# A change to a kernel

A Trainium2 kernel in raw Bass. Each change is traced through the code before it is run; then its result is given, and at the end why.

## The inputs

From the reference program:

~~~python
kernel_name = 'mk_adj_ffn_d1_adj_r2_c386f8'
~~~

The reference program's inputs, by name, type and shape:

~~~text
x: float32 [64, 128, 128]
adj: int32 [64, 128, 128]
L0_gnn_weight: float32 [3, 128, 128]
L0_gnn_w_ih: float32 [384, 128]
L0_gnn_w_hh: float32 [384, 128]
L0_gnn_b_ih: float32 [384]
L0_gnn_b_hh: float32 [384]
L0_ffn_W1: float32 [128, 512]
L0_ffn_b1: float32 [512]
L0_ffn_Wg: float32 [512, 8]
L0_ffn_bg: float32 [8]
L0_ffn_Wd: float32 [8, 512, 128]
L0_ffn_bd: float32 [8, 128]
~~~

## The kernel

This version passes the check below. Parts that the changes do not touch are left out, as marked.

~~~python
import concourse.bass as bass
from concourse import mybir
from contextlib import ExitStack
fp32 = mybir.dt.float32
f32r = mybir.dt.float32r
bf16 = mybir.dt.bfloat16
i32 = mybir.dt.int32
u32 = mybir.dt.uint32
ALU = mybir.AluOpType
ACT = mybir.ActivationFunctionType
AX = mybir.AxisListType
P = 128
GR = 4
NT = GR * P
LAYERS = 3
QUAD = 4
UNITS = QUAD * LAYERS
def build(nc, x, adj, W, w_ih, w_hh, b_ih, b_hh, W1, b1, Wg, bg, Wd, bd, out):
    GRAPHS = x.shape[0]
    GROUPS = GRAPHS // GR
    QUADS = GROUPS // QUAD
    TOK = GRAPHS * P
    HID = W1.shape[1]
    KC = HID // P
    CT = P // KC
    E = Wd.shape[0]
    EPS = 1e-5
    REGION = TOK + P
    ROW = P + 4
    MEAN, RSTD, PROB, TOKEN = P, P + 1, P + 2, P + 3
# ... lines 31 to 34 left out
    EARLY = 9
# ... lines 36 to 39 left out
    sorted_rows = nc.dram_tensor("sorted_rows", ((E + 1) * REGION, ROW), fp32).ap()
    ctx = ExitStack()
    with ctx:
        def sb(name, shape, dt=fp32):
            return ctx.enter_context(nc.sbuf_tensor(name, shape, dt))
# ... lines 45 to 51 stand in the diff
        wT = sb("wT", [P, 6, P])
        whh_hi, whh_lo = sb("whh_hi", [P, 3 * P], f32r), sb("whh_lo", [P, 3 * P], f32r)
        wf_hi, wf_lo = sb("wf_hi", [P, LAYERS, 3 * P], f32r), sb("wf_lo", [P, LAYERS, 3 * P], f32r)
        w1raw = sb("w1raw", [P, HID])
        w1_hi, w1_lo = sb("w1_hi", [P, HID], f32r), sb("w1_lo", [P, HID], f32r)
        b1c = sb("b1c", [P, KC])
# ... lines 58 to 61 left out
        bi, bh = sb("bi", [P, 3]), sb("bh", [P, 3])
        bsum = sb("bsum", [P, 3])
        xrow = sb("xrow", [P, GRAPHS, ROW])
        xres = xrow[:, :, 0:P]
        adj_i = sb("adj_i", [P, GRAPHS, P], i32)
        A = sb("A", [P, QUAD, NT], f32r)
        hT = sb("hT", [P, QUAD, NT])
        hT_hi, hT_lo = sb("hT_hi", [P, QUAD, NT], f32r), sb("hT_lo", [P, QUAD, NT], f32r)
        hn_hi, hn_lo = sb("hn_hi", [P, 2, NT], f32r), sb("hn_lo", [P, 2, NT], f32r)
        ag_hi, ag_lo = sb("ag_hi", [P, 2, NT], f32r), sb("ag_lo", [P, 2, NT], f32r)
        r_sb, cand = sb("r_sb", [P, 2, NT]), sb("cand", [P, 2, NT])
        n_sb, diff = sb("n_sb", [P, 2, NT]), sb("diff", [P, 2, NT])
        z_sb = sb("z_sb", [P, QUAD, NT])
        xn = sb("xn", [P, QUAD, NT])
        stats = sb("stats", [P, QUAD, GR, 6])
        mv = sb("mv", [P, QUAD, GR, 2])
        ids = sb("ids", [P, GRAPHS], i32)
        lgT = sb("lgT", [P, NT])
        pick = sb("pick", [P, E])
# ... lines 81 to 88 stand in the diff
        ecap = sb("ecap", [P, E])
        base = sb("base", [P, E])
        iot = sb("iot", [P, GR * E], i32)
        ecap_i = sb("ecap_i", [P, E], i32)
        tri_i = sb("tri_i", [P, E, E], i32)
        tri = sb("tri", [P, E, E])
        slot_i, slot = sb("slot_i", [P, 1], i32), sb("slot", [P, 1])
# ... lines 96 to 108 left out
        HT = adj_f[:, 0:2 * KC * NT].rearrange("p (b k n) -> p b k n", b=2, k=KC)
# ... lines 110 to 114 left out
        bank = [ctx.enter_context(nc.psum_tensor(f"bank{i}", [P, NT], fp32)) for i in range(8)]
        pR, pZ, pGH, pGI, pAG, pT, pF, pX = bank
        w_in = sem("w_in")
        ffn_in = sem("ffn_in")
        padded = sem("padded")
        b_in = sem("b_in")
        data_in = sem("data_in")
        passed = sem("passed")
        c_id, c_msk, c_gp, c_dv = sem("c_id"), sem("c_msk"), sem("c_gp"), sem("c_dv")
        wt_ps, wt_sb, wf_ps = sem("wt_ps"), sem("wt_sb"), sem("wf_ps")
        whi_done, wlo_done = sem("whi_done"), sem("wlo_done")
        w1_hi_done, w1_lo_done = sem("w1_hi_done"), sem("w1_lo_done")
        hh_ps, r_ps, z_ps, in_ps, ag_ps, t_ps, f_ps = (
            sem(n) for n in ("hh_ps", "r_ps", "z_ps", "in_ps", "ag_ps", "t_ps", "f_ps"))
        aghi_ok, r_ok, z_ok, n_ok, hnhi_ok, hthi_ok, h0_ok, h0hi_ok, x0hi_ok = (
            sem(n) for n in ("aghi_ok", "r_ok", "z_ok", "n_ok", "hnhi_ok", "hthi_ok", "h0_ok", "h0hi_ok", "x0hi_ok"))
        aglo_ok, h_ok, hnlo_ok, h0lo_ok, rhn_ok, cand_ok, x1_ok, adj_ok = (
            sem(n) for n in ("aglo_ok", "h_ok", "hnlo_ok", "h0lo_ok", "rhn_ok", "cand_ok", "x1_ok", "adj_ok"))
        bn_ok, mv_ok, var_ok, rstd_ok, xn_ok = (sem(n) for n in ("bn_ok", "mv_ok", "var_ok", "rstd_ok", "xn_ok"))
        diff_ok, zd_ok, htlo_ok, x0lo_ok = (sem(n) for n in ("diff_ok", "zd_ok", "htlo_ok", "x0lo_ok"))
        g_bn, g_mv, g_rstd, g_xn, g_t, g_xhi, g_xlo, g_w1, g_h, g_lg, g_lgT, g_pick = (
            sem("g_" + n) for n in ("bn", "mv", "rstd", "xn", "t", "xhi", "xlo", "w1", "h", "lg", "lgT", "pick"))
        g_dve, g_sh, g_oh, g_th, g_rk, g_prob, g_pos, g_out, g_pdve, g_place, g_base = (
            sem("g_" + n) for n in ("dve", "sh", "oh", "th", "rk", "prob", "pos", "out", "pdve", "place", "base"))
        g_tok, g_nw = sem("g_tok"), sem("g_nw")
        g_early, g_late = g_out, sem("g_out_late")
        tb, t_ch, tab_ps, tab_ok, pad_ok = sem("tb"), sem("t_ch"), sem("tab_ps"), sem("tab_ok"), sem("pad_ok")
        t_made, t_ends, t_zero, t_used, t_late = (sem("t_" + n) for n in ("made", "ends", "zero", "used", "late"))
        e_in, e_xn, e_t, e_xhi, e_xlo, e_w1, e_h, e_y, e_yb, e_yo, e_out = (
            sem("e_" + n) for n in ("in", "xn", "t", "xhi", "xlo", "w1", "h", "y", "yb", "yo", "out"))
# ... lines 145 to 147 left out
        def hold(eng, s, value):
            if not isinstance(value, int) or value > 0:
# ... lines 150 to 177 stand in the diff
            return 0 <= s < n
        FFN_LOADS = 16 * 6
# ... lines 180 to 228 left out
        def _(pool):
# ... lines 230 to 241 left out
            nc.gpsimd.iota(ids[:], [[P, GRAPHS]], base=0, channel_multiplier=1).then_inc(c_gp, 1)
            nc.gpsimd.iota(iot[:], [[0, GR], [-1, E]], base=E, channel_multiplier=0).then_inc(c_gp, 1)
            nc.gpsimd.iota(ecap_i[:], [[1, E]], base=0, channel_multiplier=0).then_inc(c_gp, 1)
            nc.gpsimd.iota(tri_i[:], [[1, E], [-1, E]], base=0, channel_multiplier=0).then_inc(c_gp, 1)
            nc.gpsimd.iota(slot_i[:], [[0, 1]], base=0, channel_multiplier=1).then_inc(c_gp, 1)
            nc.gpsimd.memset(padrow[:, 0:TOKEN], 0.0).then_inc(c_gp, 1)
# ... lines 248 to 287 stand in the diff
                    pool.wait_ge(g_prob, g + 1)
                    pool.wait_ge(g_pos, g + 1)
                    settle(pool)
                    for j in range(GR):
                        nc.gpsimd.indirect_dma_start(
                            out=sorted_rows, out_offset=bass.IndirectOffsetOnAxis(ap=pos[:, g, j:j + 1], axis=0),
                            in_=xrow[:, g * GR + j, :], in_offset=None).then_inc(g_early if g < EARLY else g_late, 16)
            def step(s):
                if inside(s - 1, SGROUPS):
                    b = (s - 1) % 2
                    pool.wait_ge(e_home, s)
                    for j in range(GR):
                        pool.wait_ge(e_yo, (s - 1) * GR + j + 1)
                        settle(pool)
                        nc.gpsimd.indirect_dma_start(
# ... lines 303 to 310 stand in the diff
        @block.tensor
        def _(pe):
# ... lines 313 to 318 left out
            for k, o in ((0, pR), (1, pZ), (2, pGH)):
                for j in range(3):
                    last = nc.tensor.transpose(o[:, j * P:(j + 1) * P], wraw[:, 3 * k + j, :], ident[:])
                last.then_inc(wt_ps, 1)
            pe.wait_ge(wt_sb, 2)
# ... lines 324 to 369 stand in the diff
                if exists(u):
                    if s == -1:
# ... lines 372 to 388 stand in the diff
                    w = slice(k * P, (k + 1) * P)
                    three(HB[k][:], w1_hi[:, w], w1_lo[:, w], hT_hi[:, xb, :], hT_lo[:, xb, :],
# ... lines 391 to 408 stand in the diff
                    hidden(s % 2, (0, 1), g_w1)
                if inside(s - 1, GROUPS):
                    if s == 1:
                        pe.wait_ge(ffn_in, FFN_LOADS)
                    pe.wait_ge(g_h, s * KC)
# ... lines 414 to 449 left out
            def step(s):
                if inside(s, SGROUPS):
                    pe.wait_ge(e_xhi, s + 1)
                    pe.wait_ge(e_xlo, s + 1)
                    if s == 0:
                        pe.wait_ge(g_h, GROUPS * KC)
                    hold(pe, e_h, s * KC)
                    hidden(s % 2, range(KC), e_w1)
                if inside(s + 1, SGROUPS):
                    b = (s + 1) % 2
                    pe.wait_ge(e_xn, (s + 2) * GR)
                    for j in range(GR):
                        last = nc.tensor.transpose(pT[:, j * P:(j + 1) * P], xn[:, b, j * P:(j + 1) * P], ident[:])
                    last.then_inc(e_t, 1)
                if inside(s - 1, SGROUPS):
                    b = (s - 1) % 2
                    o = (pAG, pF)[b]
                    if s - 1 == 0:
                        pe.wait_ge(tab_ok, 1)
                    if s - 1 == 1:
                        pe.wait_ge(g_pos, GROUPS)
                    if s - 1 == EARLY_SG:
                        pe.wait_ge(tab_ok, 2)
                    pe.wait_ge(e_h, s * KC)
                    hold(pe, e_yb, (s - 2) * GR)
                    for j in range(GR):
                        at = pe.value_load(wd_tab[0:1, (s - 1) * GR + j:(s - 1) * GR + j + 1], min_val=0,
                                           max_val=(E - 1) * KC * P)
                        for k in range(KC):
                            last = nc.tensor.matmul(o[:, j * P:(j + 1) * P], HT[:, b, k, j * P:(j + 1) * P],
# ... lines 480 to 487 stand in the diff
                gate_step(s)
            step(-1)
            gate_step(GROUPS)
            step(0)
            step(1)
# ... lines 493 to 498 left out
        def _(act):
# ... lines 500 to 502 left out
            nc.scalar.activation(wT[:, 0:3, :].rearrange("p g e -> p (g e)"), pR[:, 0:3 * P], ACT.Copy).then_inc(wt_sb, 1)
            act.wait_ge(wt_ps, 3)
            nc.scalar.activation(wT[:, 3:6, :].rearrange("p g e -> p (g e)"), pGH[:, 0:3 * P], ACT.Copy).then_inc(wt_sb, 1)
            nc.scalar.activation(whh_hi[:], pZ[:, 0:3 * P], ACT.Copy).then_inc(whi_done, 1)
            for l, o in enumerate((pGI, pAG, pF)):
# ... lines 508 to 558 stand in the diff
                    nc.scalar.activation(lgT[:], pAG[:], ACT.Identity, bias=bg_col[:, 0:1]).then_inc(g_lgT, 1)
                if inside(s - 2, GROUPS):
                    b = (s - 2) % 2
                    act.wait_ge(g_sh, s - 1)
                    hold(act, g_prob, s - 3)
                    nc.scalar.activation(th[:, b, :, :], sh[:, b, :, :], ACT.Tanh, scale=0.5).then_inc(g_th, 1)
                if inside(s, GROUPS):
                    gelus(s % 2, s, (2, 3), g_w1, g_h)
            def step(s):
                if inside(s, SGROUPS):
                    hold(act, e_y, s - 1)
                    gelus(s % 2, s, range(KC), e_w1, e_h)
# ... lines 571 to 578 stand in the diff
            step(0)
            gate_step(GROUPS + 1)
            for s in range(1, SGROUPS):
                step(s)
        @block.vector
        def _(dve):
# ... lines 585 to 608 stand in the diff
                dve.wait_ge(b_in, 32)
                tt(bsum[:], bi[:], bh[:], ALU.add).then_inc(c_dv, 1)
# ... lines 611 to 692 stand in the diff
                if place:
                    dve.wait_ge(g_rk, s - 2)
# ... lines 695 to 701 stand in the diff
                       ALU.subtract).then_inc(g_sh, 1)
                if place:
                    dve.wait_ge(g_place, m + 1)
# ... lines 705 to 711 stand in the diff
                if place:
# ... lines 713 to 719 stand in the diff
                if place:
# ... lines 721 to 755 stand in the diff
                if route:
                    dve.wait_ge(g_pdve, k + 3)
                    red(ssum[:, b, :], ex[:, b, :, :], AX.X, ALU.add).then_inc(g_pdve, 1)
# ... lines 759 to 782 stand in the diff
                dve.wait_ge(tab_ps, nth)
                nc.vector.tensor_copy(tables[:, :, first:first + count],
                                      pX[0:1, P:4 * P].rearrange("o (k p) -> o k p", k=3)[:, :, 0:count]).then_inc(tab_ok, 1)
            def full_blocks():
                tt(nf[:], base[:], ecap[:], ALU.subtract).then_inc(t_ch, 1)
# ... lines 788 to 852 left out
            def step(s):
# ... lines 854 to 863 left out
                if inside(s - 1, SGROUPS):
# ... lines 865 to 877 left out
                    def result(j):
                        dve.wait_ge(e_yb, (s - 1) * GR + j + 1)
                        stt(yo[:, b, j, :], yb[:, b, j, :], rows[:, r, j, PROB:PROB + 1], rows[:, r, j, 0:P],
                            ALU.mult, ALU.add).then_inc(e_yo, 1)
                    product(0)
                    for j in range(1, GR):
# ... lines 884 to 891 stand in the diff
            tabled(0, EARLY_SLOTS, 1)
            for s in range(EARLY + 4, GROUPS - 1):
                gate_step(s)
            step(-2)
            gate_step(GROUPS - 1)
# ... lines 897 to 925 left out
~~~

## The check

Each version is built for the chip and then run in the instruction-level simulator with its race detector on. The run must end, and the outputs must be finite and agree with the reference within bounds. A version can fail by a data race, a semaphore race, a deadlock, NaN or inf, wrong values, a read of memory that it has not written, or a refusal by the build. The simulator fills memory that was never written with NaN and refuses most reads of bytes that still belong to an earlier tile.

## Change 1, to the kernel above

~~~diff
--- before.py
+++ after.py
@@ -45,7 +45,7 @@
         def sem(name):
             return ctx.enter_context(nc.semaphore(name))
         ident = sb("ident", [P, P])
-        half = sb("half", [P, GR])
+        half = sb("half", [P, QUAD * GR])
         before = sb("before", [P, P], bf16)
         ones = sb("ones", [P, P], bf16)
         wraw = sb("wraw", [P, 9, P])
@@ -81,8 +81,7 @@
         sh, mt = (sb(n, [P, 2, GR, E]) for n in ("sh", "mt"))
         oh = sb("oh", [P, 2, GR + 1, E], bf16)
         th, num, den, ex, rk = (sb(n, [P, 2, GR, E]) for n in ("th", "num", "den", "ex", "rk"))
-        nw_v, nw_h, nw_a, nw_y = (sb(n, [P, 4 * GR]) for n in ("nw_v", "nw_h", "nw_a", "nw_y"))
-        nw_i = sb("nw_i", [P, 4 * GR], i32)
+        gstats = sb("gstats", [P, 2, GR, 6])
         mx, mv8, ssum, posf = (sb(n, [P, 2, GR]) for n in ("mx", "mv8", "ssum", "posf"))
         pos = sb("pos", [P, GROUPS, GR], u32)
         rev = sb("rev", [P, GR, E])
@@ -150,28 +149,28 @@
                 eng.wait_ge(s, value)
         def settle(eng):
             eng.sem_inc(passed, 1)
+        UN = UNITS * QUADS
+        KINDS = {"all": (0, 1, 2), "first": (0,), "later": (1, 2), "inner": (0, 1), "last": (2,)}
         def layer(u):
             return (u % UNITS) // QUAD
-        KINDS = {"all": (0, 1, 2), "first": (0,), "later": (1, 2), "inner": (0, 1), "last": (2,)}
-        def made(q, kind, u):
-            n = sum(1 for v in range(u + 1) if layer(v) in KINDS[kind])
-            per = len(KINDS[kind]) * QUAD
-            return n if isinstance(q, int) and q == 0 else q * per + n
-        GATE_AFTER = {3: -6, 4: -5, 5: -4, 6: -3, UNITS - 2: -2, UNITS - 1: -1, UNITS: 0, UNITS + 1: 1}
-        def gnn_steps(eng, step, gate):
-            for s in range(-3, 3):
-                step(0, s, lambda u: u >= 0)
-            with eng.Fori(0, QUADS - 1) as q:
-                for s in range(3, UNITS + 3):
-                    step(q, s, lambda u: True)
-            for s in range(3, UNITS + 3):
-                step(QUADS - 1, s, lambda u: u < UNITS)
-                if s in GATE_AFTER:
-                    gate(GATE_AFTER[s])
+        def exists(u):
+            return 0 <= u < UN
+        def first(u):
+            return exists(u) and layer(u) == 0
+        def made(kind, u):
+            return sum(1 for v in range(u + 1) if layer(v) in KINDS[kind])
+        def group(u):
+            return (u // UNITS) * QUAD + u % QUAD
+        def graph0(u):
+            return group(u) * GR
         def ahead(s):
-            return (3, 2) if s < 3 else (9, 6)
-        def graph0(q, u):
-            return q * (QUAD * GR) + (u // UNITS) * QUAD * GR + (u % QUAD) * GR
+            return (3, 3, 2, 1, 3) if s < 3 else (9, 8, 5, 2, 2)
+        STATS, SCALE, NORMAL, SPLIT, EDGES = range(5)
+        EARLY_STATS = GROUPS - QUAD
+        GATE_STATS = 3 + UNITS
+        def before_gate(g):
+            return GATE_STATS + (g // QUAD) * UNITS + (g % QUAD) * 2
+        FFN_WEIGHTS = UN - 9
         def landed(n, ways):
             return (n // ways + 1) * (GR * 16)
         def inside(s, n):
@@ -248,40 +247,44 @@
             nc.gpsimd.memset(padrow[:, TOKEN:ROW], float(NOBODY)).then_inc(c_gp, 1)
             pool.wait_ge(c_gp, 8)
             nc.gpsimd.memset(used[:, E:E + 1], 0.0).then_inc(t_zero, 1)
-            def step_gnn(q, s, exists):
+            def step_gnn(s):
                 u = s + 1
-                if exists(u) and layer(u) == 0:
-                    hold(pool, x0hi_ok, made(q, "first", u))
-                    settle(pool)
+                if first(u):
+                    hold(pool, x0hi_ok, made("first", u))
                     nc.gpsimd.tensor_tensor(hn_lo[:, u % 2, :], xn[:, u % QUAD, :],
                                             hn_hi[:, u % 2, :].bitcast(fp32), ALU.subtract).then_inc(x0lo_ok, 1)
                 u = s - 1
                 if exists(u):
                     g, b = u % QUAD, u % 2
-                    hold(pool, n_ok, made(q, "all", u))
-                    settle(pool)
+                    hold(pool, n_ok, made("all", u))
                     nc.gpsimd.tensor_tensor(diff[:, b, :], hT[:, g, :], n_sb[:, b, :], ALU.subtract).then_inc(diff_ok, 1)
-                    hold(pool, diff_ok, made(q, "all", u))
-                    settle(pool)
+                    hold(pool, diff_ok, made("all", u))
                     nc.gpsimd.tensor_tensor(diff[:, b, :], z_sb[:, g, :], diff[:, b, :], ALU.mult).then_inc(zd_ok, 1)
+                u = s + ahead(s)[SCALE]
+                if first(u):
+                    var = mv[:, u % QUAD, :, 1]
+                    hold(pool, mv_ok, made("first", u))
+                    nc.gpsimd.tensor_scalar(var, var, EPS, None, ALU.add).then_inc(var_ok, 1)
+                    hold(pool, var_ok, made("first", u))
+                    nc.gpsimd.tensor_tensor(var, var, half[:, 0:GR], ALU.pow).then_inc(rstd_ok, 1)
                 u = s - 2
                 if exists(u) and layer(u) < LAYERS - 1:
                     g = u % QUAD
-                    hold(pool, hthi_ok, made(q, "inner", u))
-                    settle(pool)
+                    hold(pool, hthi_ok, made("inner", u))
                     nc.gpsimd.tensor_tensor(hT_lo[:, g, :], hT[:, g, :], hT_hi[:, g, :].bitcast(fp32),
                                             ALU.subtract).then_inc(htlo_ok, 1)
-                u = s + ahead(s)[0]
-                if exists(u) and layer(u) == 0:
-                    var = mv[:, u % QUAD, :, 1]
-                    hold(pool, mv_ok, made(q, "first", u))
-                    settle(pool)
-                    nc.gpsimd.tensor_scalar(var, var, EPS, None, ALU.add).then_inc(var_ok, 1)
-                    hold(pool, var_ok, made(q, "first", u))
-                    settle(pool)
-                    nc.gpsimd.tensor_tensor(var, var, half[:], ALU.pow).then_inc(rstd_ok, 1)
+                if s in (2 * UNITS, 3 * UNITS, 4 * UNITS):
+                    row_scales(s // UNITS - 2)
+            def row_scales(batch):
+                var = xrow[:, batch * QUAD * GR:(batch + 1) * QUAD * GR, RSTD]
+                pool.wait_ge(g_mv, (batch + 1) * QUAD)
+                nc.gpsimd.tensor_scalar(var, var, EPS, None, ALU.add).then_inc(g_nw, 1)
+                pool.wait_ge(g_nw, batch + 1)
+                nc.gpsimd.tensor_tensor(var, var, half[:], ALU.pow).then_inc(g_rstd, 1)
             def gate_step(s):
                 g = s - 3
+                if s == 8:
+                    row_scales(QUADS - 1)
                 if inside(g, GROUPS):
                     if g == 0:
                         pool.wait_ge(g_tok, 1)
@@ -303,8 +306,9 @@
                             out=h_out, out_offset=bass.IndirectOffsetOnAxis(
                                 ap=home[:, s - 1, j:j + 1], axis=0),
                             in_=yo[:, b, j, :], in_offset=None, bounds_check=TOK - 1, oob_is_err=False).then_inc(e_out[b], 16)
-            gnn_steps(pool, step_gnn, gate_step)
-            for s in range(2, GROUPS + 3):
+            for s in range(-3, UN + 1):
+                step_gnn(s)
+            for s in range(3, GROUPS + 3):
                 gate_step(s)
             for s in range(1, SGROUPS + 1):
                 step(s)
@@ -324,46 +328,48 @@
             for l, o in enumerate((pGI, pAG, pF)):
                 nc.tensor.matmul(o[:, 0:3 * P], wT[:, 3 + l, :], wT[:, 0:3, :].rearrange("p g e -> p (g e)"),
                                  start=True, stop=True).then_inc(wf_ps, 1)
-            def step_gnn(q, s, exists):
+            def step_gnn(s):
                 g, b = s % QUAD, s % 2
                 if exists(s):
                     if layer(s) == 0:
-                        hold(pe, h0hi_ok, made(q, "first", s))
-                        hold(pe, h0lo_ok, made(q, "first", s))
+                        hold(pe, h0hi_ok, made("first", s))
+                        hold(pe, h0lo_ok, made("first", s))
                     else:
-                        hold(pe, hthi_ok, made(q, "inner", s - 4))
-                        hold(pe, htlo_ok, made(q, "inner", s - 4))
+                        hold(pe, hthi_ok, made("inner", s - 4))
+                        hold(pe, htlo_ok, made("inner", s - 4))
                     for k, (o, freed) in enumerate(((pR, r_ok), (pZ, z_ok), (pGH, rhn_ok))):
-                        hold(pe, freed, made(q, "all", s - 1))
+                        hold(pe, freed, made("all", s - 1))
                         w = slice(k * P, (k + 1) * P)
                         last = three(o[:], whh_hi[:, w], whh_lo[:, w], hT_hi[:, g, :], hT_lo[:, g, :],
                                      start=True, stop=(k == 2))
                     last.then_inc(hh_ps, 1)
                 u = s - 3
                 if exists(u) and layer(u) == LAYERS - 1:
-                    hold(pe, h_ok, made(q, "all", u))
-                    if layer(u - 1) == LAYERS - 1:
-                        hold(pe, x1_ok, made(q, "last", u - 1))
+                    hold(pe, h_ok, made("all", u))
+                    hold(pe, x1_ok, made("last", u - 1))
                     for j in range(GR):
                         last = nc.tensor.transpose(pF[:, j * P:(j + 1) * P], hT[:, u % QUAD, j * P:(j + 1) * P], ident[:])
                     last.then_inc(f_ps, 1)
                 u = s + 1
                 if exists(u):
                     if layer(u) == 0:
-                        hold(pe, xn_ok, made(q, "first", u))
+                        hold(pe, xn_ok, made("first", u))
                         src = xn
                     else:
-                        hold(pe, h_ok, made(q, "all", u - 4))
+                        hold(pe, h_ok, made("all", u - 4))
                         src = hT
+                    hold(pe, h0_ok, made("first", u - 1))
                     for j in range(GR):
                         last = nc.tensor.transpose(pT[:, j * P:(j + 1) * P], src[:, u % QUAD, j * P:(j + 1) * P], ident[:])
                     last.then_inc(t_ps, 1)
+                if u == UN:
+                    turned(0)
                 if exists(s):
-                    hold(pe, aghi_ok, made(q, "all", s))
-                    hold(pe, aglo_ok, made(q, "all", s))
+                    hold(pe, aghi_ok, made("all", s))
+                    hold(pe, aglo_ok, made("all", s))
                     for k, (o, done) in enumerate(((pR, r_ps), (pZ, z_ps), (pGI, in_ps))):
                         if k == 2:
-                            hold(pe, cand_ok, made(q, "all", s - 1))
+                            hold(pe, cand_ok, made("all", s - 1))
                         w = slice(k * P, (k + 1) * P)
                         three(o[:], wf_hi[:, layer(s), w], wf_lo[:, layer(s), w], ag_hi[:, b, :], ag_lo[:, b, :],
                               start=(k == 2), stop=True).then_inc(done, 1)
@@ -372,17 +378,23 @@
                         pe.wait_ge(whi_done, LAYERS + 1)
                         pe.wait_ge(wlo_done, LAYERS + 1)
                     if layer(u) == 0:
-                        hold(pe, adj_ok, made(q, "first", u))
-                        hold(pe, x0hi_ok, made(q, "first", u))
-                        hold(pe, x0lo_ok, made(q, "first", u))
+                        hold(pe, adj_ok, made("first", u))
+                        hold(pe, x0hi_ok, made("first", u))
+                        hold(pe, x0lo_ok, made("first", u))
                     else:
-                        hold(pe, hnhi_ok, made(q, "later", u))
-                        hold(pe, hnlo_ok, made(q, "later", u))
+                        hold(pe, hnhi_ok, made("later", u))
+                        hold(pe, hnlo_ok, made("later", u))
                     for j in range(GR):
                         c = slice(j * P, (j + 1) * P)
                         nc.tensor.matmul(pAG[:, c], hn_hi[:, u % 2, c], A[:, u % QUAD, c], start=True, stop=False)
                         last = nc.tensor.matmul(pAG[:, c], hn_lo[:, u % 2, c], A[:, u % QUAD, c], start=False, stop=True)
                     last.then_inc(ag_ps, 1)
+            def turned(g):
+                pe.wait_ge(g_xn, g + 1)
+                hold(pe, g_xlo, g)
+                for j in range(GR):
+                    last = nc.tensor.transpose(pT[:, j * P:(j + 1) * P], xn[:, g % 4, j * P:(j + 1) * P], ident[:])
+                last.then_inc(g_t, 1)
             HB = (pR, pZ, pGH, pGI)
             def hidden(xb, chunks, done):
                 for k in chunks:
@@ -391,18 +403,13 @@
                           start=True, stop=True).then_inc(done, 1)
             def gate_step(s):
                 if inside(s + 1, GROUPS):
-                    b4 = (s + 1) % 4
-                    pe.wait_ge(g_xn, s + 2)
-                    hold(pe, g_xlo, s + 1)
-                    for j in range(GR):
-                        last = nc.tensor.transpose(pT[:, j * P:(j + 1) * P], xn[:, b4, j * P:(j + 1) * P], ident[:])
-                    last.then_inc(g_t, 1)
+                    turned(s + 1)
                 if inside(s, GROUPS):
                     if s == 0:
                         pe.wait_ge(w1_hi_done, 1)
                         pe.wait_ge(w1_lo_done, 1)
                         for read in (r_ok, z_ok, rhn_ok, cand_ok):
-                            pe.wait_ge(read, QUADS * UNITS)
+                            pe.wait_ge(read, UN)
                     pe.wait_ge(g_xhi, s + 1)
                     pe.wait_ge(g_xlo, s + 1)
                     hold(pe, g_h, s * KC - 2)
@@ -480,8 +487,12 @@
                                                     wd_sb[:, bass.ds(at + k * P, P)],
                                                     start=(k == 0), stop=(k == KC - 1))
                     last.then_inc(e_y, 1)
-            gnn_steps(pe, step_gnn, gate_step)
-            for s in range(2, EARLY + 4):
+            for s in range(-3, UN):
+                step_gnn(s)
+            for s in range(3):
+                step_gnn(UN + s)
+                gate_step(s)
+            for s in range(3, EARLY + 4):
                 gate_step(s)
             table(1)
             for s in range(EARLY + 4, GROUPS):
@@ -508,51 +519,62 @@
                 act.wait_ge(wf_ps, l + 1)
                 nc.scalar.activation(wf_hi[:, l, :], o[:, 0:3 * P], ACT.Copy).then_inc(whi_done, 1)
             act.wait_ge(c_dv, 1)
-            def step_gnn(q, s, exists):
-                b = s % 2
+            def new_state(u):
+                hold(act, cand_ok, made("all", u))
+                nc.scalar.activation(n_sb[:, u % 2, :], cand[:, u % 2, :], ACT.Tanh, bias=bi[:, 2:3]).then_inc(n_ok, 1)
+            def rows_high(u):
+                hold(act, xn_ok, made("first", u))
+                nc.scalar.activation(hn_hi[:, u % 2, :], xn[:, u % QUAD, :], ACT.Copy).then_inc(x0hi_ok, 1)
+            def step_gnn(s):
+                b, u = s % 2, s + 1
                 if exists(s):
-                    hold(act, ag_ps, made(q, "all", s))
+                    hold(act, ag_ps, made("all", s))
                     nc.scalar.activation(ag_hi[:, b, :], pAG[:], ACT.Copy).then_inc(aghi_ok, 1)
-                u = s - 1
+                if exists(s - 1):
+                    new_state(s - 1)
+                if s < 3 and first(s + ahead(s)[SPLIT]):
+                    rows_high(s + ahead(s)[SPLIT])
                 if exists(u):
-                    hold(act, cand_ok, made(q, "all", u))
-                    nc.scalar.activation(n_sb[:, u % 2, :], cand[:, u % 2, :], ACT.Tanh, bias=bi[:, 2:3]).then_inc(n_ok, 1)
-                u = s + 1
-                if exists(u) and layer(u) == 0:
-                    hold(act, xn_ok, made(q, "first", u))
-                    nc.scalar.activation(hn_hi[:, u % 2, :], xn[:, u % QUAD, :], ACT.Copy).then_inc(x0hi_ok, 1)
-                u = s - 2
-                if exists(u) and layer(u) < LAYERS - 1:
-                    hold(act, h_ok, made(q, "all", u))
-                    nc.scalar.activation(hT_hi[:, u % QUAD, :], hT[:, u % QUAD, :], ACT.Copy).then_inc(hthi_ok, 1)
-                u = s + 1
-                if exists(u):
-                    hold(act, t_ps, made(q, "all", u))
+                    hold(act, t_ps, made("all", u))
                     if layer(u) == 0:
-                        nc.scalar.activation(hT[:, u % QUAD, :], pT[:], ACT.Copy).then_inc(h0_ok, 1)
                         nc.scalar.activation(hT_hi[:, u % QUAD, :], pT[:], ACT.Copy).then_inc(h0hi_ok, 1)
                     else:
                         nc.scalar.activation(hn_hi[:, u % 2, :], pT[:], ACT.Copy).then_inc(hnhi_ok, 1)
+                if u == UN:
+                    turned_high(0)
                 if exists(s):
-                    hold(act, r_ps, made(q, "all", s))
+                    hold(act, r_ps, made("all", s))
                     nc.scalar.activation(r_sb[:, b, :], pR[:], ACT.Sigmoid, bias=bsum[:, 0:1]).then_inc(r_ok, 1)
-                    hold(act, z_ps, made(q, "all", s))
+                    hold(act, z_ps, made("all", s))
                     nc.scalar.activation(z_sb[:, s % QUAD, :], pZ[:], ACT.Sigmoid, bias=bsum[:, 1:2]).then_inc(z_ok, 1)
+                if first(u):
+                    nc.scalar.activation(hT[:, u % QUAD, :], pT[:], ACT.Copy).then_inc(h0_ok, 1)
+                u = s - 2
+                if exists(u) and layer(u) < LAYERS - 1:
+                    hold(act, h_ok, made("all", u))
+                    nc.scalar.activation(hT_hi[:, u % QUAD, :], hT[:, u % QUAD, :], ACT.Copy).then_inc(hthi_ok, 1)
+                if s >= 3 and first(s + ahead(s)[SPLIT]):
+                    rows_high(s + ahead(s)[SPLIT])
+                if s == FFN_WEIGHTS:
+                    act.wait_ge(ffn_in, FFN_LOADS)
+                    nc.scalar.activation(w1_hi[:], w1raw[:], ACT.Copy).then_inc(w1_hi_done, 1)
+            def turned_high(g):
+                act.wait_ge(g_t, g + 1)
+                nc.scalar.activation(hT_hi[:, g % 2, :], pT[:], ACT.Copy).then_inc(g_xhi, 1)
             def gelus(hb, s, chunks, ready, done):
                 for k in chunks:
                     hold(act, ready, s * KC + k + 1)
                     nc.scalar.activation(HT[:, hb, k, :], HB[k][:], ACT.Gelu, bias=b1c[:, k:k + 1]).then_inc(done, 1)
             HB = (pR, pZ, pGH, pGI)
             def gate_step(s):
-                if s == -6:
-                    act.wait_ge(ffn_in, FFN_LOADS)
-                    nc.scalar.activation(w1_hi[:], w1raw[:], ACT.Copy).then_inc(w1_hi_done, 1)
-                if inside(s + 1, GROUPS):
-                    act.wait_ge(g_t, s + 2)
-                    nc.scalar.activation(hT_hi[:, (s + 1) % 2, :], pT[:], ACT.Copy).then_inc(g_xhi, 1)
+                if s > 0 and inside(s + 1, GROUPS):
+                    turned_high(s + 1)
                 if inside(s, GROUPS):
                     hold(act, g_lg, s - 1)
                     gelus(s % 2, s, (0, 1), g_w1, g_h)
+                if s == 0:
+                    turned_high(1)
+                    new_state(UN - 1)
                 if inside(s - 1, GROUPS):
                     act.wait_ge(g_lg, s)
                     hold(act, g_pick, s - 1)
@@ -571,8 +593,9 @@
                 if inside(s + 1, SGROUPS):
                     act.wait_ge(e_t, s + 2)
                     nc.scalar.activation(hT_hi[:, (s + 1) % 2, :], pT[:], ACT.Copy).then_inc(e_xhi, 1)
-            gnn_steps(act, step_gnn, gate_step)
-            for s in range(2, GROUPS):
+            for s in range(-3, UN):
+                step_gnn(s)
+            for s in range(GROUPS):
                 gate_step(s)
             step(-1)
             gate_step(GROUPS)
@@ -585,24 +608,38 @@
             tt, ts = nc.vector.tensor_tensor, nc.vector.tensor_scalar
             stt, red = nc.vector.scalar_tensor_tensor, nc.vector.tensor_reduce
             dve.wait_ge(c_gp, 8)
-            def row_stats(b, graph, bn, bn_at, mv_done):
+            def row_stats(u):
+                dve.wait_ge(data_in, (group(u) + 1) * 32)
                 for j in range(GR):
-                    last = nc.vector.bn_stats(stats[:, b, j, :], xres[:, graph + j, :] if isinstance(graph, int)
-                                              else xres[:, bass.ds(graph + j, 1), :].rearrange("p o c -> p (o c)"))
-                last.then_inc(bn, 1)
-                hold(dve, bn, bn_at)
-                settle(dve)
+                    last = nc.vector.bn_stats(stats[:, u % QUAD, j, :], xres[:, graph0(u) + j, :])
+                last.then_inc(bn_ok, 1)
+            def row_moments(u):
+                dve.wait_ge(bn_ok, made("first", u))
                 for j in range(GR):
-                    last = nc.vector.bn_aggr(mv[:, b, j, :], stats[:, b, j, :])
-                last.then_inc(mv_done, 1)
-            def normalise(b, graph, done):
+                    last = nc.vector.bn_aggr(mv[:, u % QUAD, j, :], stats[:, u % QUAD, j, :])
+                last.then_inc(mv_ok, 1)
+            def normalise(u, j):
+                return stt(xn[:, u % QUAD, j * P:(j + 1) * P], xres[:, graph0(u) + j, :], mv[:, u % QUAD, j, 0:1],
+                           mv[:, u % QUAD, j, 1:2].to_broadcast([P, P]), ALU.subtract, ALU.mult)
+            def gate_stats(g, j):
+                return nc.vector.bn_stats(gstats[:, g % 2, j, :], xres[:, g * GR + j, :])
+            def gate_moments(g):
+                dve.wait_ge(g_bn, g + 1)
                 for j in range(GR):
-                    last = ts(xn[:, b, j * P:(j + 1) * P],
-                              xres[:, graph + j, :] if isinstance(graph, int)
-                              else xres[:, bass.ds(graph + j, 1), :].rearrange("p o c -> p (o c)"),
-                              mv[:, b, j, 0:1], mv[:, b, j, 1:2],
-                              ALU.subtract, ALU.mult)
-                last.then_inc(done, 1)
+                    last = nc.vector.bn_aggr(xrow[:, g * GR + j, MEAN:PROB], gstats[:, g % 2, j, :])
+                last.then_inc(g_mv, 1)
+            def gate_normal(g, j):
+                at = g * GR + j
+                return stt(xn[:, g % 4, j * P:(j + 1) * P], xres[:, at, :], xrow[:, at, MEAN:RSTD],
+                           xrow[:, at, RSTD:PROB].to_broadcast([P, P]), ALU.subtract, ALU.mult)
+            def gate_rows(g):
+                dve.wait_ge(g_rstd, g // QUAD + 1)
+                for j in range(GR):
+                    last = gate_normal(g, j)
+                last.then_inc(g_xn, 1)
+            def turned_low(g):
+                dve.wait_ge(g_xhi, g + 1)
+                tt(hT_lo[:, g % 2, :], pT[:], hT_hi[:, g % 2, :].bitcast(fp32), ALU.subtract).then_inc(g_xlo, 1)
             def weights_low():
                 dve.wait_ge(whi_done, 1)
                 tt(whh_lo[:], pZ[:, 0:3 * P], whh_hi[:].bitcast(fp32), ALU.subtract).then_inc(wlo_done, 1)
@@ -611,82 +648,114 @@
                 for l, o in enumerate((pGI, pAG, pF)):
                     dve.wait_ge(whi_done, l + 2)
                     tt(wf_lo[:, l, :], o[:, 0:3 * P], wf_hi[:, l, :].bitcast(fp32), ALU.subtract).then_inc(wlo_done, 1)
-            def step_gnn(q, s, exists):
-                b = s % 2
-                if exists(s):
-                    hold(dve, aghi_ok, made(q, "all", s))
-                    tt(ag_lo[:, b, :], pAG[:], ag_hi[:, b, :].bitcast(fp32), ALU.subtract).then_inc(aglo_ok, 1)
-                u = s - 2
-                if exists(u):
-                    hold(dve, zd_ok, made(q, "all", u))
+            def step_gnn(s):
+                b, look = s % 2, ahead(s)
+                measured, normal, edges = s + look[STATS], s + look[NORMAL], s + look[EDGES]
+                def state(u):
+                    hold(dve, zd_ok, made("all", u))
                     tt(hT[:, u % QUAD, :], n_sb[:, u % 2, :], diff[:, u % 2, :], ALU.add).then_inc(h_ok, 1)
-                u = s + 1
-                if exists(u):
+                def residual(u):
+                    hold(dve, f_ps, made("last", u))
+                    gx = xres[:, graph0(u):graph0(u) + GR, :]
+                    tt(gx, pF[:].rearrange("p (g n) -> p g n", g=GR), gx, ALU.add).then_inc(x1_ok, 1)
+                def rows_low(u):
                     if layer(u) == 0:
-                        hold(dve, h0hi_ok, made(q, "first", u))
+                        hold(dve, h0hi_ok, made("first", u))
                         tt(hT_lo[:, u % QUAD, :], pT[:], hT_hi[:, u % QUAD, :].bitcast(fp32), ALU.subtract).then_inc(h0lo_ok, 1)
                     else:
-                        hold(dve, hnhi_ok, made(q, "later", u))
+                        hold(dve, hnhi_ok, made("later", u))
                         tt(hn_lo[:, u % 2, :], pT[:], hn_hi[:, u % 2, :].bitcast(fp32), ALU.subtract).then_inc(hnlo_ok, 1)
-                u = s - 3
-                if exists(u) and layer(u) == LAYERS - 1:
-                    hold(dve, f_ps, made(q, "last", u))
-                    gx = xres[:, bass.ds(graph0(q, u), GR), :]
-                    tt(gx, pF[:].rearrange("p (g n) -> p g n", g=GR), gx, ALU.add).then_inc(x1_ok, 1)
+                def adjacency(u):
+                    ts(A[:, u % QUAD, :].rearrange("p (g n) -> p g n", g=GR),
+                       adj_i[:, graph0(u):graph0(u) + GR, :], 0, None, ALU.not_equal).then_inc(adj_ok, 1)
                 if exists(s):
-                    hold(dve, r_ok, made(q, "all", s))
+                    hold(dve, aghi_ok, made("all", s))
+                    tt(ag_lo[:, b, :], pAG[:], ag_hi[:, b, :].bitcast(fp32), ALU.subtract).then_inc(aglo_ok, 1)
+                if exists(s - 2):
+                    state(s - 2)
+                if exists(s - 3) and layer(s - 3) == LAYERS - 1:
+                    residual(s - 3)
+                if s >= 3:
+                    if first(measured):
+                        row_stats(measured)
+                    if first(normal):
+                        dve.wait_ge(rstd_ok, made("first", normal))
+                        normalise(normal, 0)
+                        normalise(normal, 1)
+                    between(s)
+                if exists(s + 1):
+                    rows_low(s + 1)
+                if s + 1 == UN:
+                    turned_low(0)
+                if exists(s):
+                    hold(dve, r_ok, made("all", s))
                     stt(cand[:, b, :], pGH[:], bh[:, 2:3], r_sb[:, b, :], ALU.add, ALU.mult).then_inc(rhn_ok, 1)
-                u = s + ahead(s)[1]
-                if exists(u) and layer(u) == 0:
-                    hold(dve, rstd_ok, made(q, "first", u))
-                    normalise(u % QUAD, graph0(q, u), xn_ok)
-                u = s + ahead(s)[0]
-                if exists(u) and layer(u) == 0:
-                    hold(dve, data_in, made(q, "first", u) * 32)
-                    row_stats(u % QUAD, graph0(q, u), bn_ok, made(q, "first", u), mv_ok)
-                u = s + 3
-                if exists(u) and layer(u) == 0:
-                    ts(A[:, u % QUAD, :].rearrange("p (g n) -> p g n", g=GR),
-                       adj_i[:, bass.ds(graph0(q, u), GR), :], 0, None, ALU.not_equal).then_inc(adj_ok, 1)
+                if s < 3:
+                    if first(normal):
+                        dve.wait_ge(rstd_ok, made("first", normal))
+                        for j in range(GR):
+                            last = normalise(normal, j)
+                        last.then_inc(xn_ok, 1)
+                    if first(measured):
+                        row_stats(measured)
+                        row_moments(measured)
+                    if first(edges):
+                        adjacency(edges)
                 if exists(s):
-                    hold(dve, in_ps, made(q, "all", s))
-                    hold(dve, rhn_ok, made(q, "all", s))
+                    hold(dve, in_ps, made("all", s))
+                    hold(dve, rhn_ok, made("all", s))
                     tt(cand[:, b, :], pGI[:], cand[:, b, :], ALU.add).then_inc(cand_ok, 1)
-                if isinstance(q, int) and s == -2:
+                if s >= 3:
+                    if first(measured):
+                        row_moments(measured)
+                    if first(normal):
+                        normalise(normal, 2)
+                        normalise(normal, 3).then_inc(xn_ok, 1)
+                    if first(edges):
+                        adjacency(edges)
+                    for g in range(EARLY_STATS):
+                        if s == before_gate(g):
+                            dve.wait_ge(x1_ok, g + 1)
+                            gate_stats(g, 0)
+                            gate_stats(g, 1)
+                        if s == before_gate(g) + 1:
+                            gate_stats(g, 2)
+                            gate_stats(g, 3).then_inc(g_bn, 1)
+                if s == -2:
                     weights_low()
-            ROUNDS = 3
-            NEWTON = 4 + 3 * ROUNDS - 1
+            def between(s):
+                for g in range(EARLY_STATS):
+                    if s == before_gate(g) + (4, 3, 3, 2)[g % QUAD]:
+                        gate_moments(g)
+                w = s - FFN_WEIGHTS
+                if w == 0:
+                    dve.wait_ge(c_id, 2)
+                    red(pick[:], ident[:].rearrange("p (k c) -> p c k", k=KC)[:, 0:E, :], AX.X, ALU.add).then_inc(c_dv, 1)
+                    nc.vector.tensor_copy(rev[:].rearrange("p g e -> p (g e)"), iot[:]).then_inc(tb, 1)
+                    ts(tri[:], tri_i[:], 0.0, None, ALU.is_ge).then_inc(t_ch, 1)
+                if w == 1:
+                    dve.wait_ge(w1_hi_done, 1)
+                    tt(w1_lo[:], w1raw[:], w1_hi[:].bitcast(fp32), ALU.subtract).then_inc(w1_lo_done, 1)
+                if w == 2:
+                    nc.vector.tensor_copy(slot[:], slot_i[:]).then_inc(t_ch, 1)
+                    ts(ecap[:], ecap_i[:], float(REGION), None, ALU.mult).then_inc(tb, 1)
+                    ts(base[:], ecap_i[:], float(REGION), None, ALU.mult).then_inc(tb, 1)
+                if w == 5:
+                    nc.vector.tensor_copy(xrow[:, :, TOKEN], ids[:]).then_inc(g_tok, 1)
+                if w in (3, 4, 6):
+                    gate_rows((3, 4, 6).index(w))
             ROUTE, PLACE, SOFT = 3, 3, 4
             def gate_step(s):
-                if s == -6:
-                    dve.wait_ge(c_id, 2)
-                    red(pick[:], ident[:].rearrange("p (k c) -> p c k", k=KC)[:, 0:E, :], AX.X, ALU.add).then_inc(c_dv, 1)
-                    dve.wait_ge(w1_hi_done, 1)
-                    tt(w1_lo[:], w1raw[:], w1_hi[:].bitcast(fp32), ALU.subtract).then_inc(w1_lo_done, 1)
-                    nc.vector.tensor_copy(rev[:].rearrange("p g e -> p (g e)"), iot[:]).then_inc(tb, 1)
-                    ts(tri[:], tri_i[:], 0.0, None, ALU.is_ge).then_inc(t_ch, 1)
-                    nc.vector.tensor_copy(slot[:], slot_i[:]).then_inc(t_ch, 1)
-                    nc.vector.tensor_copy(xrow[:, :, TOKEN], ids[:]).then_inc(g_tok, 1)
-                    ts(ecap[:], ecap_i[:], float(REGION), None, ALU.mult).then_inc(tb, 1)
-                    ts(base[:], ecap_i[:], float(REGION), None, ALU.mult).then_inc(tb, 1)
-                    dve.wait_ge(x1_ok, (QUADS - 1) * QUAD)
                 if s == 2:
                     dve.wait_ge(x1_ok, GROUPS)
                     dve.wait_ge(tb, 3)
                 route, place = inside(s - 2, GROUPS), inside(s - 3, GROUPS)
-                turn, norm, stat = inside(s + 1, GROUPS), inside(s + 2, GROUPS), inside(s + 6, GROUPS)
-                b, d, b2, b6 = (s - 2) % 2, (s - 3) % 2, (s + 2) % 4, (s + 6) % 4
+                turn, norm = inside(s + 1, GROUPS), inside(s + 3, GROUPS)
+                measured = s - 2 + EARLY_STATS
+                stat = s >= 2 and inside(measured, GROUPS)
+                b, d = (s - 2) % 2, (s - 3) % 2
                 n, m, k = (s - 2) * ROUTE, (s - 3) * PLACE, (s - 2) * SOFT
                 lg = pX[:, 0:GR * E].rearrange("p (g e) -> p g e", g=GR)
-                def rows_of(graph):
-                    return xres[:, graph, :]
-                def kept(graph, start, end):
-                    return xrow[:, graph, start:end]
-                def normal(j):
-                    return ts(xn[:, b2, j * P:(j + 1) * P], rows_of((s + 2) * GR + j),
-                              kept((s + 2) * GR + j, MEAN, RSTD), kept((s + 2) * GR + j, RSTD, PROB), ALU.subtract, ALU.mult)
-                def stat_of(j):
-                    return nc.vector.bn_stats(stats[:, b6, j, :], rows_of((s + 6) * GR + j))
                 if route:
                     dve.wait_ge(g_pick, s - 1)
                     red(mx[:, b, :], lg, AX.X, ALU.max).then_inc(g_dve, 1)
@@ -695,7 +764,7 @@
                     tt(rk[:, d, :, :], pF[:, 0:GR * E].rearrange("p (g e) -> p g e", g=GR),
                        base[:].unsqueeze(1).to_broadcast([P, GR, E]), ALU.add).then_inc(g_place, 1)
                 if stat:
-                    stat_of(0)
+                    gate_stats(measured, 0)
                 if route:
                     dve.wait_ge(g_dve, n + 1)
                     tt(sh[:, b, :, :], lg, mx[:, b, :].unsqueeze(2).to_broadcast([P, GR, E]),
@@ -705,7 +774,7 @@
                     tt(base[:], pF[:, GR * E:(GR + 1) * E], base[:], ALU.add).then_inc(g_base, 1)
                     tt(rk[:, d, :, :], rk[:, d, :, :], oh[:, d, 0:GR, :], ALU.mult).then_inc(g_place, 1)
                 if stat:
-                    stat_of(1)
+                    gate_stats(measured, 1)
                 if route:
                     dve.wait_ge(g_sh, s - 1)
                     stt(mt[:, b, :, :], sh[:, b, :, :], 0.0, rev[:], ALU.is_ge, ALU.mult).then_inc(g_dve, 1)
@@ -713,7 +782,7 @@
                     dve.wait_ge(g_place, m + 2)
                     red(posf[:, d, :], rk[:, d, :, :], AX.X, ALU.add).then_inc(g_place, 1)
                 if stat:
-                    stat_of(2)
+                    gate_stats(measured, 2)
                 if route:
                     dve.wait_ge(g_dve, n + 2)
                     red(mv8[:, b, :], mt[:, b, :, :], AX.X, ALU.max).then_inc(g_dve, 1)
@@ -721,35 +790,30 @@
                     dve.wait_ge(g_place, m + 3)
                     nc.vector.tensor_copy(pos[:, s - 3, :], posf[:, d, :]).then_inc(g_pos, 1)
                 if stat:
-                    stat_of(3).then_inc(g_bn, 1)
+                    gate_stats(measured, 3).then_inc(g_bn, 1)
                 if route:
                     dve.wait_ge(g_dve, n + 3)
                     tt(oh[:, b, 0:GR, :], mt[:, b, :, :], mv8[:, b, :].unsqueeze(2).to_broadcast([P, GR, E]),
                        ALU.is_equal).then_inc(g_oh, 1)
                 if stat:
-                    hold(dve, g_bn, s + 7)
-                    settle(dve)
-                    for j in range(GR):
-                        last = nc.vector.bn_aggr(kept((s + 6) * GR + j, MEAN, PROB), stats[:, b6, j, :])
-                    last.then_inc(g_mv, 1)
+                    gate_moments(measured)
                 if turn:
-                    dve.wait_ge(g_xhi, s + 2)
-                    tt(hT_lo[:, (s + 1) % 2, :], pT[:], hT_hi[:, (s + 1) % 2, :].bitcast(fp32), ALU.subtract).then_inc(g_xlo, 1)
+                    turned_low(s + 1)
                 if norm:
-                    dve.wait_ge(g_rstd, (s + 2) // 4 + 1)
-                    normal(0)
+                    dve.wait_ge(g_rstd, (s + 3) // QUAD + 1)
+                    gate_normal(s + 3, 0)
                 if norm:
-                    normal(1)
+                    gate_normal(s + 3, 1)
                 if route:
                     dve.wait_ge(g_th, s - 1)
                     ts(den[:, b, :, :], th[:, b, :, :], -1.0, 1.0, ALU.mult, ALU.add).then_inc(g_pdve, 1)
                 if norm:
-                    normal(2)
+                    gate_normal(s + 3, 2)
                 if route:
                     dve.wait_ge(g_pdve, k + 1)
                     nc.vector.reciprocal(num[:, b, :, :], den[:, b, :, :]).then_inc(g_pdve, 1)
                 if norm:
-                    normal(3).then_inc(g_xn, 1)
+                    gate_normal(s + 3, 3).then_inc(g_xn, 1)
                 if route:
                     dve.wait_ge(g_pdve, k + 2)
                     stt(ex[:, b, :, :], th[:, b, :, :], 1.0, num[:, b, :, :], ALU.add, ALU.mult).then_inc(g_pdve, 1)
@@ -759,24 +823,6 @@
                 if route:
                     dve.wait_ge(g_pdve, k + 4)
                     nc.vector.reciprocal(xrow[:, (s - 2) * GR:(s - 1) * GR, PROB], ssum[:, b, :]).then_inc(g_prob, 1)
-                if stat and b6 == 3:
-                    var = xrow[:, (s + 3) * GR:(s + 7) * GR, RSTD]
-                    hold(dve, g_mv, s + 7)
-                    q = (s + 6) // 4 * NEWTON
-                    ts(nw_v[:], var, EPS, None, ALU.add).then_inc(g_nw, 1)
-                    ts(nw_h[:], var, EPS, -0.5, ALU.add, ALU.mult).then_inc(g_nw, 1)
-                    hold(dve, g_nw, q + 2)
-                    ts(nw_i[:], nw_v[:].bitcast(i32), 1, None, ALU.arith_shift_right).then_inc(g_nw, 1)
-                    hold(dve, g_nw, q + 3)
-                    ts(nw_y[:].bitcast(i32), nw_i[:], -1.0, float(0x5f3759df), ALU.mult, ALU.add).then_inc(g_nw, 1)
-                    for r in range(ROUNDS):
-                        hold(dve, g_nw, q + 4 + 3 * r)
-                        tt(nw_a[:], nw_y[:], nw_h[:], ALU.mult).then_inc(g_nw, 1)
-                        hold(dve, g_nw, q + 5 + 3 * r)
-                        tt(nw_a[:], nw_a[:], nw_y[:], ALU.mult).then_inc(g_nw, 1)
-                        hold(dve, g_nw, q + 6 + 3 * r)
-                        stt(nw_y[:] if r < ROUNDS - 1 else var, nw_a[:], 1.5, nw_y[:], ALU.add, ALU.mult).then_inc(
-                            g_nw if r < ROUNDS - 1 else g_rstd, 1)
                 if place:
                     dve.wait_ge(g_base, s - 2)
             def tabled(first, count, nth):
@@ -884,8 +930,12 @@
                         product(j)
                         result(j - 1)
                     result(GR - 1)
-            gnn_steps(dve, step_gnn, gate_step)
-            for s in range(2, EARLY + 3):
+            for s in range(-3, UN):
+                step_gnn(s)
+            for s in range(3):
+                step_gnn(UN + s)
+                gate_step(s)
+            for s in range(3, EARLY + 3):
                 gate_step(s)
             full_blocks()
             gate_step(EARLY + 3)
~~~

### Trace

1. The hunks in order.
   - `half` widens to `[P, QUAD * GR]`.
   - The `nw_*` tiles go and `gstats` comes.
   - `made` and `graph0` lose `q`, `ahead` grows to five entries, and `exists`, `first`, `group`, `before_gate` and `FFN_WEIGHTS` are added.
   - Pool is unrolled to `UN` inclusive, the `settle` calls in its `step_gnn` go, and `row_scales` does EPS and pow on `xrow[..., RSTD]`.
   - PE gains a `h0_ok` hold on pT and `turned`, with the last GNN steps interleaved with gates 0..2.
   - Act splits `h0_ok` from `h0hi_ok`, moves `rows_high` earlier and puts `new_state(UN - 1)` into gate 0.
   - DVE gets `stt` normalisation, spread statistics, `gate_rows` and `turned_low`, and loses the Newton block.

2. Constants. `row_scales` fires at s = 24, 36, 48 for batches 0..2 and at gate 8 for `QUADS - 1`. This fits QUADS = 4, UN = 48, GROUPS = 16, EARLY_STATS = 12 and FFN_WEIGHTS = 39. SBUF shrinks: +48 and +192 bytes against -320.

3. Do the lookaheads cover each first-layer unit once? STATS: s = -3..0 give units 0..3, and from s = 3 `s + 9` gives 12..15 at 3..6. SCALE: -3..0, then `s + 8` gives 12 at s = 4. NORMAL: -2..1, then 12 at s = 7. SPLIT: -1..2, then 12 at s = 10. EDGES: -3..0, then 12 at s = 10. Each consumer follows its producer, so `mv_ok`, `rstd_ok`, `xn_ok`, `x0hi_ok` and `adj_ok` increment in the order `made` counts.

4. Does startup lock? DVE at -3 measures unit 0 and increments `mv_ok`; Pool at -3 scales it; DVE at -2 normalises; Act at -1 runs `rows_high(0)`; Pool at -1 makes x0lo. PE at -1 transposes on `xn_ok` 1. At step 0 PE transposes unit 1 after `h0_ok` 1, which Act issued at the end of step -1. Nothing points forward.

5. Can the earlier `rows_high(12)` overwrite a live `hn_hi[0]`? Unit 10 used that slot. Its aggregation is PE step 9, and Act at step 10 begins with `hold(act, ag_ps, made("all", s))`, i.e. ag_ps 11, before the write. Pool writes `hn_lo[0]` only after `x0hi_ok` for unit 12, which follows that wait. For `A[0]`, last read for unit 8, DVE at step 10 is past `aghi_ok` 11.

6. Is pT overwritten before the delayed `hT` copy reads it? PE now has `hold(pe, h0_ok, made("first", u - 1))` before the transposes. The other readers are covered by `h0hi_ok` and `h0lo_ok` at `exists(s)`, and later layers by `hnhi_ok`/`hnlo_ok` before the previous aggregation. Pool's diff reads `hT` after `n_ok`, which Act issues after the copy in its FIFO. Closed.

7. A second question on pT: `h0hi_ok` now fires before Act's copy into `hT`, so DVE's `tt(hT_lo..., pT[:], ...)` and Act's `activation(hT..., pT[:])` are both released. At s = -1 no sigmoid lies between, so the two reads overlap. Formerly both Act reads preceded `h0hi_ok`. The Trainium skill's PSUM page says that ScalarE and VectorE reads of one bank and quadrant collide on silicon. Neither access writes, so values and a read/write race analysis are unaffected; whether the simulator flags read with read is not shown. This stays open as a risk.

8. Gate statistics. g = 0: stats at 15 and 16 after `x1_ok` 1 (residual at step 11), moments at 19. g = 1: 17, 18, moments 20. g = 2: 19, 20, moments 22. g = 3: 21, 22, moments 23. `gstats[0]` is reused at 19 after `between` ran the moments for g = 0. Pool at 24 waits `g_mv` 4, already reachable. Last early group 11: stats 45, 46, moments 47; Pool at 48 waits `g_mv` 12. Late groups 12..15 run in gates 2..5 after `x1_ok` GROUPS.

9. `g_rstd` order. `gate_rows(0..2)` at 42, 43, 45 need 1. Gate 1 normalises group 4 and needs 2 (Pool 36). Gate 5 needs 3 (Pool 48). Gate 9 needs 4: `row_scales(3)` at Pool gate 8 follows Pool gate 7's wait `g_pos` 5, met at DVE gate 7. Not a cycle. The pow operands are both `[P, 16]` fp32 in SBUF, an operation Pool already ran. RAW on MEAN is ordered through `g_mv`, Pool and `g_rstd`.

10. The tail. PE step 47 runs `turned(0)` after `g_xn` 1, with pT free since PE 46 waited `hnlo_ok` for unit 47. Act 47 runs `turned_high(0)` and DVE 47 `turned_low(0)`. PE then does step 48 (transposes unit 45 into pF) and gate 0: `turned(1)` with `g_xlo` 1, then the hidden matmuls after `cand_ok` UN. Act gate 0 does two gelus, `turned_high(1)` and `new_state(47)`. Pool 48 then makes zd, DVE step 49 makes `h_ok` for unit 47, and PE step 50 transposes it. DVE gate 0 needs `g_xhi` 2, issued before `new_state(47)`. No engine waits on a later item of its own queue.

11. Slots in the tail. `hT_hi[0..1]` last served hh of units 44 and 45, finished before. `xn[0..2]` last served units 36..38, read by PE, Act and Pool by about step 37, so 42 is safe. `xn[0]` for group 4 is written after `g_xhi` 2, which follows transpose 0.

12. Moved setup. `w1_hi` at Act 39 waits `ffn_in`; `w1_lo` at DVE 40 waits `w1_hi_done`; `tri`, `slot`, `ecap` and `base` keep their counts, and `x1_ok` plus `tb` 3 are awaited at gate 2. Removed `settle` calls only incremented `passed`; the data waits beside them remain.

13. Normalisation as `stt` with `to_broadcast([P, P])` computes the same (x - mean) * rstd, with one scalar and two SBUF fp32 tensors, which is legal on VectorE.

14. Weighing. Counts, slots and tail order all close. The riskiest new access is Act's late copy from pT: the PE hold on `h0_ok` closes it against overwriting, and only the read-with-read bank overlap with DVE remains. The forecast is a pass, with a PSUM bank conflict as the main alternative.

Verdict before the run: it passes the check (chance of passing: 73 in 100).

### Result

The version failed with a data race.

~~~text
PsumBankConflict: PSUM bank conflict (core 0): DVE READ(bank5) and the earlier Activation READ(bank5) both use PSUM bank 5, partitions 0-31, and nothing orders them: the earlier instruction is Activation instruction #11 and engine DVE is only synchronized with Activation instructions through #10.
Prior Instruction I-7993 : ACT Activation out=[dt.float32@hT_set:[[2048, 128], [1, 512]]] in=[dt.float32@bank5_set:[[512, 128], [1, 512]], 0, 1, 0] func=ActivationFunctionType.Copy  update:S[h0_ok]++1
Current Instruction I-9087 : DVE TensorTensor wait:S[h0hi_ok]>=1 out=[dt.float32r@hT_lo_set:[[2048, 128], [1, 512]]] in=[dt.float32@bank5_set:[[512, 128], [1, 512]], dt.float32@hT_hi_set:[[2048, 128], [1, 512]]] op=AluOpType.subtract  update:S[h0lo_ok]++1
~~~

## Trying a fix

Step 7 found it: bank5 is `pT`; Activation #11 is the `h0_ok` copy into `hT`, while DVE's `hT_lo` subtract waits only for `h0hi_ok`, through #10. Holding Act's delayed copy on `h0lo_ok` orders the two reads and leaves `h0hi_ok` early.

~~~diff
--- before.py
+++ after.py
@@ -549,4 +549,5 @@
                     nc.scalar.activation(z_sb[:, s % QUAD, :], pZ[:], ACT.Sigmoid, bias=bsum[:, 1:2]).then_inc(z_ok, 1)
                 if first(u):
+                    hold(act, h0lo_ok, made("first", u))
                     nc.scalar.activation(hT[:, u % QUAD, :], pT[:], ACT.Copy).then_inc(h0_ok, 1)
                 u = s - 2
~~~

For every first-layer unit DVE's read of `pT` now completes before Act's second read, and PE still holds on `h0_ok` before overwriting. DVE reaches `rows_low(s + 1)` without needing anything after Act's new wait, and `made` counts the unit's own increment, so no cycle appears. The printed `turned_high`/`turned_low` pairs and later layers are already ordered. The remaining risk is a race in the tail or statistics that the first message hid. Chance of passing: 82 in 100.

The patched version passed the check.

The run confirms that the added hold removes the reported conflict and that nothing else the check tests for shows; the patched version was not run on a chip. The patch cures the fault and keeps the early `h0hi_ok`. It gives up the overlap of the two reads of `pT`: Act, and its later `hthi_ok` copy, now wait for DVE's `rows_low`. The printed lines show no other place to mend.

## Why change 1 failed

The Trainium skill's PSUM page gives the rule: two engines on one bank and quadrant conflict, reads against reads included. Before the change Act copied `pT` into `hT` first, and the next Act copy raised `h0hi_ok`, so DVE's wait covered both reads. On a chip, where the reads overlap in time, that page says colliding readers mostly get wrong data and an error status is raised.

The trace in hindsight. Step 7 found the exact pair. Its error was the closing: it assumed that two reads might not count, saying that whether the simulator flags them was not shown. Its statement that values are unaffected because neither access writes was false for a chip.

The check fails a version by a data race, and the page that the step cited includes reads against reads. In the printed lines only PE waited on `h0_ok`, DVE's subtract waited only for `h0hi_ok`, and Act's copy waited for nothing that follows that subtract, so nothing ordered the pair. That was enough to forecast a failure, yet step 14 ranked this missing order as a remaining risk and forecast a pass.

Step 6 holds but is narrower than it looks: the PE hold on `h0_ok` protects `pT` from overwriting, not from simultaneous readers.

To carry over. When a change moves one engine's read of a PSUM bank past the semaphore increment that releases another engine's read of that bank, check that the two reads are still ordered, since ScalarE and VectorE reads of one bank and quadrant conflict even though neither writes.
